# A change to a kernel

A Trainium2 kernel in raw Bass. Each change is traced through the code before it is run; then its result is given, and at the end why.

## The inputs

The reference program's inputs, by name, type and shape:

~~~text
x: float32 [8, 224, 512]
ctx_1024: float32 [8, 750, 512]
fside_1xSxS2_0: float32 [1, 224, 750]
mask_BxS2_bk0: bool [8, 750]
L0_xattn_in_proj_w: float32 [1536, 512]
L0_xattn_in_proj_b: float32 [1536]
L0_xattn_out_proj_w: float32 [512, 512]
L0_xattn_out_proj_b: float32 [512]
L0_ffn_prototypes: float32 [32, 512]
L0_ffn_B: float32 [32, 16, 512]
L0_ffn_A: float32 [32, 512, 16]
L0_ffn_bias: float32 [32, 512]
L0_ffn_temp: float32 []
~~~

## The kernel

This version passes the check below. Parts that the changes do not touch are left out, as marked.

~~~python
import itertools
import numpy as np
from contextlib import ExitStack
import concourse.bass as bass
from concourse import mybir
F32 = mybir.dt.float32
F32R = mybir.dt.float32r
U8 = mybir.dt.uint8
ALU = mybir.AluOpType
ACT = mybir.ActivationFunctionType
AX = mybir.AxisListType
P = 128
B, T, E = 8, 224, 512
S = 750
H, D = 16, 32
NP, RK = 32, 16
KT = E // P
HG = P // D
NG = H // HG
TC = 2
TW = T // TC
ST = 6
SW = S // ST
SH = (376, 374)
SO = (0, 376)
UG = HG * TC
UB = H * TC
SCALE = float(D) ** -0.5
EPS = 1e-5
FMAX = float(np.finfo(np.float32).max)
def apart(eng, passed):
    eng.sem_inc(passed, 1)
def layer_norm_stats(nc, eng, x, stats, mv, veps, sem, n, passed):
    apart(eng, passed)
    for c in range(TC):
        nc.vector.bn_stats(stats[:, c, :], x[:, c, :]).then_inc(sem, 1)
    eng.wait_ge(sem, n + 2)
    apart(eng, passed)
    for c in range(TC):
        nc.vector.bn_aggr(mv[:, c, :], stats[:, c, :]).then_inc(sem, 1)
    eng.wait_ge(sem, n + 4)
    return nc.vector.tensor_scalar(veps[:, :], mv[:, :, 1], EPS, None, ALU.add)
def rsqrt_refined(nc, eng, sd, veps, r, t, sem, n):
    nc.vector.reciprocal(r[:, :], sd[:, :]).then_inc(sem, 1)
    eng.wait_ge(sem, n + 1)
    nc.vector.tensor_tensor(t[:, 0, :], r[:, :], r[:, :], ALU.mult).then_inc(sem, 1)
    eng.wait_ge(sem, n + 2)
    nc.vector.tensor_tensor(t[:, 1, :], t[:, 0, :], veps[:, :], ALU.mult).then_inc(sem, 1)
    eng.wait_ge(sem, n + 3)
    nc.vector.tensor_scalar(t[:, 2, :], t[:, 1, :], -0.5, 1.5, ALU.mult, ALU.add).then_inc(sem, 1)
    eng.wait_ge(sem, n + 4)
    nc.vector.tensor_tensor(t[:, 3, :], t[:, 2, :], r[:, :], ALU.mult).then_inc(sem, 1)
    eng.wait_ge(sem, n + 5)
def cut(tensor, at, shape):
    flat = tensor[:, :, :].rearrange("p a b -> p (a b)")
    return flat[0:shape[0], at:at + shape[1] * shape[2]].rearrange("p (a b) -> p a b", a=shape[1])
HC = 376
HALF_AT = (0, S - HC)
K_AT = (0, 2)
UNITS = B * UB
BT = ST // 2
NSC = 3
NPB = 3
CHUNKS_AT = (20, 23, 26, 29, UB + 1, UB + 2, UB + 3, UB + 9, UB + 10, UB + 13, UB + 17, UB + 18)
EARLY = 3
OUT_AT = (8, 15, 22)
OUT_UNITS = tuple(tuple(u for u in range(first, first + 7) if u % UG != 1)[0:6] for first in OUT_AT)
SPLITS_AT = {5: 0, 11: 1, 19: 2, 26: 3}
BIASES_AT = {7: 0, 15: 1, 22: 2, 29: 3}
ATTENDED_AT = {2: 0, 9: 1, 17: 2, 24: 3}
MASKED = 2.0 ** 127
BIAS_MAX = 2.0 ** 126
KEYS, VALUES, QUERIES = "keys", "values", "queries"
KEY_TILES = [(KEYS, i) for i in range(2 * NG)]
VALUE_TILES = [(VALUES, s) for s in range(ST)]
QUERY_TILES = [(QUERIES, j) for j in range(NG // 2)]
FIRST_TILES = KEY_TILES + QUERY_TILES + VALUE_TILES
NEXT_TILES = [tile for half in range(2) for pair in itertools.zip_longest(
# ... lines 79 to 81 left out
NT = len(FIRST_TILES)
HALF_A_TILES = (2 * NG + NG // 2 + 3, 2 * NG)
STEPS = {KEYS: 3 * KT, VALUES: 3 * KT, QUERIES: 6 * KT}
WEIGHT = {KEYS: 171, VALUES: 231, QUERIES: 110}
X_AT = (4, 5)
def tiles_of(b):
    return FIRST_TILES if b == 0 else NEXT_TILES
def tile_ends(b):
    return list(itertools.accumulate(STEPS[kind] for kind, i in tiles_of(b)))
def tile_count(pos):
    b, n = divmod(pos, NT)
    kind = tiles_of(b)[n][0]
    a_batch = [k for k, i in FIRST_TILES].count(kind)
    return kind, b * a_batch + [k for k, i in tiles_of(b)[0:n + 1]].count(kind)
def step_shares(b):
    cost = [WEIGHT[kind] for kind, i in tiles_of(b) for m in range(STEPS[kind])]
    last = UB
# ... lines 99 to 111 left out
CUTS = [None] + [step_shares(b) for b in range(1, B)]
def key_staging(b, i):
    return (i % NG, i // NG) if b == 0 else (i % 2, 2 + NG * (b - 1) + i // 2)
def query_staging(b, j):
    return (1 - j, 0) if b == 0 else (0, 2 * b - 1 + j)
def ended(w, *pieces):
    b, u = w // UB + 1, w % UB
    if w < 0 or b >= B:
        return []
    cuts, ends = CUTS[b][u], tile_ends(b)
    return [(b, n) for n in range(NT) for p in pieces if cuts[p] < ends[n] <= cuts[p + 1]]
class Shared:
    def __init__(self, nc, ctx):
        def sb(name, shape, dt=F32):
            return ctx.enter_context(nc.sbuf_tensor(name, shape, dt))
# ... lines 127 to 134 left out
        self.v_first = sb("v_first", [P, ST, E])
        self.x1_first = cut(self.v_first, 0, [TW, EARLY * TC, E])
        self.at_hi = sb("at_hi", [P, KT, T], F32R)
        self.at_lo = sb("at_lo", [P, KT, T], F32R)
        self.bo_row = sb("bo_row", [TW, E])
        self.xb = sb("xb", [TW, TC, E])
        self.at_loaded = ctx.enter_context(nc.semaphore("at_loaded"))
        self.xr_loaded = ctx.enter_context(nc.semaphore("xr_loaded"))
        self.bo_loaded = ctx.enter_context(nc.semaphore("bo_loaded"))
        self.at_hi_ready = ctx.enter_context(nc.semaphore("at_hi_ready"))
        self.at_ready = ctx.enter_context(nc.semaphore("at_ready"))
        self.xb_ready = ctx.enter_context(nc.semaphore("xb_ready"))
        self.o_ready = ctx.enter_context(nc.semaphore("o_ready"))
        self.x1_ready = ctx.enter_context(nc.semaphore("x1_ready"))
        self.y2_ready = ctx.enter_context(nc.semaphore("y2_ready"))
        self.attn_stored = [ctx.enter_context(nc.semaphore(f"attn_stored{p}")) for p in range(2)]
def load_attended(eng, sh, x, attn_t, b, at_loaded, xr_loaded):
    eng.dma_start(sh.at_in, attn_t[b].rearrange("(g p) t -> p g t", p=P)).then_inc(at_loaded, 16)
    eng.dma_start(sh.x_res, x[b].rearrange("(c t) e -> t c e", c=TC)).then_inc(xr_loaded, 16)
def split_attended(eng, sh, part, at_loaded, loads, b, passed):
    hi, lo = part
    eng.wait_ge(at_loaded, 16 * loads)
    apart(eng, passed)
    eng.tensor_scalar(hi[:, :, :], sh.at_in, 1.0, 0.0, ALU.mult, ALU.add).then_inc(sh.at_hi_ready, 1)
    eng.wait_ge(sh.at_hi_ready, b + 1)
    eng.tensor_tensor(lo[:, :, :], sh.at_in, hi[:, :, :].bitcast(F32), ALU.subtract).then_inc(sh.at_ready, 1)
def add_output_bias(eng, sh, xr_loaded, loads):
    eng.wait_ge(xr_loaded, 16 * loads)
    for c in range(TC):
        last = eng.tensor_tensor(sh.xb[:, c, :], sh.x_res[:, c, :], sh.bo_row[:, :], ALU.add)
    last.then_inc(sh.xb_ready, 1)
def weave(nc, x, ctx_t, bias, mask, w_in_t, b_in, bv, b_out, scratch, attn_t, w_dram, sh):
    with ExitStack() as ctx:
        def sb(name, shape, dt=F32):
            return ctx.enter_context(nc.sbuf_tensor(name, shape, dt))
        def sem(name):
            return ctx.enter_context(nc.semaphore(name))
        def ps(name, shape):
            return ctx.enter_context(nc.psum_tensor(name, shape, F32))
# ... lines 174 to 176 left out
        NBLK = 3
        MROW = NBLK * D
# ... lines 179 to 283 left out
            def load_half(b, f):
                eng.dma_start(ctx_raw[:, :, :],
                              ctx_t[b, :, HALF_AT[f]:HALF_AT[f] + HC].rearrange("(k p) s -> p k s", p=P))\
                   .then_inc(ctx_loaded[f], 16)
            def load_x(b):
                eng.dma_start(x_in[:, :, :], x[b].rearrange("(c t) e -> t c e", c=TC)).then_inc(x_loaded, 16)
# ... lines 290 to 325 left out
            def store_attn(n):
                b, g = divmod(n, NG)
                eng.wait_ge(attn_ready, n + 1)
                eng.dma_start(attn_t[b, g * P:(g + 1) * P, :], attn[n % 2][:, :]).then_inc(attn_stored[n % 2], 16)
# ... lines 330 to 395 left out
        def _(eng):
# ... lines 397 to 400 left out
            def split(b, f, k):
                src = ctx_raw[:, k, :]
                eng.wait_ge(ctx_loaded[f], 16 * b)
                if k == 0:
                    eng.wait_ge(acc_ready, NT * (b - 1) + (HALF_A_TILES[b > 1] if f == 0 else NT))
                eng.tensor_scalar(ctx_hi[f][:, k, :], src, 1.0, 0.0, ALU.mult, ALU.add).then_inc(ctx_hi_done[f], 1)
                eng.wait_ge(ctx_hi_done[f], KT * b + k + 1)
                eng.tensor_tensor(ctx_lo[f][:, k, :], src, ctx_hi[f][:, k, :].bitcast(F32), ALU.subtract)\
                   .then_inc(ctx_ready[f], 1)
            def widen(n):
                eng.wait_ge(rsum_ready, n + 1)
                if n:
                    eng.wait_ge(out_ready, n)
                eng.tensor_copy(rsum_wide[:, :, :, :],
                                rsum[:, :].rearrange("t (c r) -> t c r", c=TC).unsqueeze(3)
                                .broadcast_to([TW, TC, HG, D])).then_inc(rsum_wide_ready, 1)
            def load_weights(i):
                j, k = divmod(i, KT)
                if i >= 2:
                    eng.wait_ge(wf_lo_done, i - 1)
                eng.dma_start(wf_stage[i % 2], w_dram[j][k * P:(k + 1) * P, :]).then_inc(wf_loaded[i % 2], 16)
            def split_weights(i):
                j, k = divmod(i, KT)
                eng.wait_ge(wf_loaded[i % 2], 16 * (i // 2 + 1))
                eng.tensor_scalar(w_hi[j][:, k, :], wf_stage[i % 2], 1.0, 0.0, ALU.mult, ALU.add)\
                   .then_inc(wf_hi_done, 1)
                eng.wait_ge(wf_hi_done, i + 1)
                eng.tensor_tensor(w_lo[j][:, k, :], wf_stage[i % 2], w_hi[j][:, k, :].bitcast(F32), ALU.subtract)\
                   .then_inc(wf_lo_done, 1)
            def root(b):
                eng.wait_ge(veps_ready, b + 1)
                eng.tensor_tensor(rstd[:, :], veps[:, :], halves[:, :], ALU.pow).then_inc(root_ready, 1)
# ... lines 433 to 502 left out
            def high_x(b, c, src):
                if b and c == 0:
                    eng.wait_ge(acc_ready, NT * (b - 1) + NT)
                eng.wait_ge(xt_ps_ready, TC * b + c + 1)
                nc.scalar.activation(xt_hi[:, :, c * TW:(c + 1) * TW],
                                     src[:, 0:KT * TW].rearrange("p (k t) -> p k t", k=KT),
                                     ACT.Copy).then_inc(xt_hi_ready, 1)
            def exp(w):
                eng.wait_ge(added, w + 1)
                nc.scalar.activation(scores[:, w % NSC, :], scores[:, w % NSC, :], ACT.Exp,
                                     bias=neg_max[:, w % UB:w % UB + 1], scale=-1.0,
                                     accum_out=sums[:, w % UB:w % UB + 1]).then_inc(exp_done, 1)
            def copy(w):
                q, h = divmod(w, HG)
                if h == 0 and q >= NPB:
                    eng.wait_ge(weigh_done, (q - NPB) // TC + 1)
                eng.wait_ge(prob_ready[1], w + 1)
                nc.scalar.activation(probs_sb[q % NPB][0:SW, h * ST + BT:(h + 1) * ST, :],
                                     prob_ps[1][0:SW, 0:BT * TW].rearrange("p (s t) -> p s t", s=BT),
                                     ACT.Copy).then_inc(prob_copied[1], 1)
            def sums_out(n):
                eng.wait_ge(out_ready, n + 1)
                nc.scalar.activation(rsum_t[:, :], out_ps[:, 256:256 + T], ACT.Copy).then_inc(rsum_t_ready, 1)
            def high_queries(k):
                eng.wait_ge(wq_loaded[k], 16)
                nc.scalar.activation(w_hi[0][:, k, :], w_stage[0][:, k, :], ACT.Copy, scale=-SCALE)\
                    .then_inc(wq_hi_ready, 1)
            def high_values(k):
                eng.wait_ge(wv_loaded[k], 16)
                nc.scalar.activation(w_hi[2][:, k, :], w_stage[2][:, k, :], ACT.Copy).then_inc(wv_hi_ready, 1)
# ... lines 533 to 579 left out
        def _(eng):
            def low_tile(b, n):
                kind, i = tiles_of(b)[n]
                src = acc[n % 2]
                if kind == KEYS:
# ... lines 585 to 587 left out
                    nc.vector.scalar_tensor_tensor(
                        k_lo[r][:, 0:SH[f]], src[:, 0:SH[f]], bias_col[:, NG + g:NG + g + 1],
                        k_hi[r][:, 0:SH[f]].bitcast(F32), ALU.add, ALU.subtract).then_inc(k_ready, 1)
                elif kind == VALUES:
                    if b >= 2:
# ... lines 593 to 600 left out
                else:
                    r, before = query_staging(b, i)
                    eng.wait_ge(q_hi_ready, NG * b + 2 * i + 2)
                    for m in range(2):
                        g = 2 * i + m
                        last = nc.vector.scalar_tensor_tensor(
                            q_lo[r][:, m, :], src[:, m * T:(m + 1) * T], nbq[:, g:g + 1],
                            q_hi[r][:, m, :].bitcast(F32), ALU.add, ALU.subtract)
                    last.then_inc(q_ready, 1)
            def low_x(b, c, src):
                eng.wait_ge(xt_hi_ready, TC * b + c + 1)
                nc.vector.tensor_tensor(xt_lo[:, :, c * TW:(c + 1) * TW],
                                        src[:, 0:KT * TW].rearrange("p (k t) -> p k t", k=KT),
                                        xt_hi[:, :, c * TW:(c + 1) * TW].bitcast(F32), ALU.subtract)\
                    .then_inc(xt_ready, 1)
            def x_stats(b, c):
                eng.wait_ge(x_loaded, 16 * (b + 1))
                nc.vector.bn_stats(stats[:, c, :], x_in[:, c, :]).then_inc(stat_step, 1)
            def x_variance(b):
                eng.wait_ge(stat_step, 2 * TC * b + TC)
                for c in range(TC):
                    nc.vector.bn_aggr(mv[:, c, :], stats[:, c, :]).then_inc(stat_step, 1)
                eng.wait_ge(stat_step, 2 * TC * (b + 1))
                nc.vector.tensor_scalar(veps[:, :], mv[:, :, 1], EPS, None, ALU.add).then_inc(veps_ready, 1)
            def residual(b, c):
                if c == 0:
                    eng.wait_ge(sh.xb_ready, b + 1)
                    eng.wait_ge(weigh_done, NG * (B - 1))
                eng.wait_ge(sh.o_ready, TC * b + c + 1)
                nc.vector.tensor_tensor(sh.x1_first[:, TC * b + c, :], acc[c][0:TW, :], sh.xb[:, c, :], ALU.add)\
                    .then_inc(sh.x1_ready, 1)
            def row_stats(c):
                eng.wait_ge(sh.x1_ready, c + 1)
                nc.vector.bn_stats(stats[:, c, :], sh.x1_first[:, c, :]).then_inc(stat_step, 1)
            def normalise_rows():
                eng.wait_ge(newton_step, 4 * B + 4)
                eng.wait_ge(wf_lo_done, len(w_dram) * KT)
                for c in range(TC):
                    last = nc.vector.tensor_scalar(sh.y2[:, c, :], sh.x1_first[:, c, :], mv[:, c, 0:1],
                                                   nwt[:, 3, c:c + 1], ALU.subtract, ALU.mult)
                last.then_inc(sh.y2_ready, 1)
            def newton(b):
                eng.wait_ge(root_ready, b + 1)
                nc.vector.tensor_tensor(nwt[:, 0, :], rstd[:, :], rstd[:, :], ALU.mult).then_inc(newton_step, 1)
                eng.wait_ge(newton_step, 4 * b + 1)
                nc.vector.tensor_tensor(nwt[:, 1, :], nwt[:, 0, :], veps[:, :], ALU.mult).then_inc(newton_step, 1)
                eng.wait_ge(newton_step, 4 * b + 2)
                nc.vector.tensor_scalar(nwt[:, 2, :], nwt[:, 1, :], -0.5, 1.5, ALU.mult, ALU.add)\
                    .then_inc(newton_step, 1)
                eng.wait_ge(newton_step, 4 * b + 3)
                nc.vector.tensor_tensor(nwt[:, 3, :], nwt[:, 2, :], rstd[:, :], ALU.mult).then_inc(newton_step, 1)
            def normalise(b, c):
                eng.wait_ge(newton_step, 4 * b + 4)
                nc.vector.tensor_scalar(x_in[:, c, :], x_in[:, c, :], mv[:, c, 0:1], nwt[:, 3, c:c + 1],
                                        ALU.subtract, ALU.mult).then_inc(xn_ready, 1)
            def low_queries(k):
                eng.wait_ge(wq_hi_ready, k + 1)
                nc.vector.scalar_tensor_tensor(w_lo[0][:, k, :], w_stage[0][:, k, :], -SCALE,
                                               w_hi[0][:, k, :].bitcast(F32), ALU.mult, ALU.subtract)\
                    .then_inc(wq_ready, 1)
            def low_values(k):
                eng.wait_ge(wv_hi_ready, k + 1)
                nc.vector.tensor_tensor(w_lo[2][:, k, :], w_stage[2][:, k, :], w_hi[2][:, k, :].bitcast(F32),
                                        ALU.subtract).then_inc(wv_ready, 1)
            def negate_bias(c):
                eng.wait_ge(bias_loaded, 16)
                nc.vector.tensor_scalar(neg_bias[:, c, :], neg_bias[:, c, :], -1.0, BIAS_MAX, ALU.mult, ALU.min)\
                    .then_inc(bias_ready, 1)
            def add(w):
                if w >= NSC:
                    eng.wait_ge(prob_ready[1], w - NSC + 1)
                eng.wait_ge(score_ready, w + 1)
                at = 786 * (w % 2)
                nc.vector.tensor_tensor_reduce(
                    out=scores[:, w % NSC, :], in0=score_ps[:, at:at + S], in1=neg_bias[:, w // HG % TC, :],
                    scale=1.0, scalar=FMAX, op0=ALU.add, op1=ALU.min,
                    accum_out=neg_max[:, w % UB:w % UB + 1]).then_inc(added, 1)
            def copy(w):
                q, h = divmod(w, HG)
                if h == 0 and q >= NPB:
                    eng.wait_ge(weigh_done, (q - NPB) // TC + 1)
                eng.wait_ge(prob_ready[0], w + 1)
                nc.vector.tensor_copy(probs_sb[q % NPB][0:SW, h * ST:h * ST + BT, :],
                                      prob_ps[0][0:SW, 0:BT * TW].rearrange("p (s t) -> p s t", s=BT))\
                    .then_inc(prob_copied[0], 1)
            def invert(n):
                eng.wait_ge(exp_done, UG * (n + 1))
                if n:
                    eng.wait_ge(rsum_wide_ready, n)
                g = n % NG
                nc.vector.reciprocal(rsum[:, :], sums[:, g * UG:(g + 1) * UG]).then_inc(rsum_ready, 1)
            def output(n):
                eng.wait_ge(rsum_t_ready, n + 1)
                eng.wait_ge(attn_stored[n % 2], 1 + 16 * (n // 2))
                nc.vector.tensor_tensor(attn[n % 2][:, :], out_ps[:, 0:T], rsum_t[:, :], ALU.mult)\
                    .then_inc(attn_ready, 1)
# ... lines 697 to 699 left out
            for k in range(KT):
                eng.wait_ge(wk_hi_ready, k + 1)
                nc.vector.tensor_tensor(w_lo[1][:, k, :], w_stage[1][:, k, :], w_hi[1][:, k, :].bitcast(F32),
                                        ALU.subtract).then_inc(wk_ready, 1)
                eng.wait_ge(ctx_hi_done[0], k + 1)
                nc.vector.tensor_tensor(ctx_lo[0][:, k, :], ctx_raw[:, k, :], ctx_hi[0][:, k, :].bitcast(F32),
                                        ALU.subtract).then_inc(ctx_ready[0], 1)
            eng.wait_ge(bias_col_loaded, 16)
            nc.vector.tensor_scalar(nbq[:, :], bias_col[:, 0:NG], -SCALE, None, ALU.mult).then_inc(nbq_ready, 1)
            eng.wait_ge(nbq_ready, 1)
            for n in range(NT):
# ... lines 711 to 722 left out
                if n < 2:
                    for k in range(2 * n, 2 * n + 2):
                        eng.wait_ge(ctx_hi_done[1], k + 1)
                        nc.vector.tensor_tensor(ctx_lo[1][:, k, :], ctx_raw_b[:, k, :],
                                                ctx_hi[1][:, k, :].bitcast(F32), ALU.subtract)\
                            .then_inc(ctx_ready[1], 1)
                if n in (2, 2 * NG + 4):
# ... lines 730 to 789 left out
        def _(eng):
# ... lines 791 to 793 left out
            PASSES = ((0, 0), (0, 1), (1, 0))
            def project_steps(b, m0, m1):
                first = 0
                for n, (kind, i) in enumerate(tiles_of(b)):
# ... lines 798 to 832 left out
                    first = end
            def project_out(n, m0, m1):
                for m in range(m0, m1):
                    c, r = divmod(m, 3 * NG)
                    k, (a, d) = r // 3, PASSES[r % 3]
                    if m == 0:
                        eng.wait_ge(sh.at_ready, n + 1)
                    if r == 0:
                        if n == 0:
                            kind, count = tile_count(NT * B - TC + c)
                            eng.wait_ge(evacuated[kind], count)
                        else:
                            eng.wait_ge(sh.x1_ready, TC * (n - 1) + c + 1)
                    last = nc.tensor.matmul(acc[c][0:TW, :], at_part[n % 2][a][:, k, c * TW:(c + 1) * TW],
                                            w_part[d][0][:, k, :], start=(r == 0), stop=(r == 3 * NG - 1))
                    if r == 3 * NG - 1:
                        last.then_inc(sh.o_ready, 1)
            def turn_x(b, c, dst):
                eng.wait_ge(xn_ready, TC * b + c + 1)
                for k in range(KT):
                    last = nc.tensor.transpose(dst[:, k * TW:(k + 1) * TW], x_in[:, c, k * P:(k + 1) * P],
                                               ident[0:TW, 0:TW])
                last.then_inc(xt_ps_ready, 1)
# ... lines 856 to 872 left out
            def turn(w, j):
                if j == 0:
                    eng.wait_ge(exp_done, w + 1)
                if w:
                    eng.wait_ge(prob_copied[j], w)
                for s in range(BT):
                    last = nc.tensor.transpose(prob_ps[j][0:SW, s * TW:(s + 1) * TW],
                                               scores[:, w % NSC, (BT * j + s) * SW:(BT * j + s + 1) * SW],
                                               ident[0:TW, 0:TW])
                last.then_inc(prob_ready[j], 1)
# ... lines 883 to 896 left out
            def turn_sums(n):
                eng.wait_ge(rsum_wide_ready, n + 1)
                for c in range(TC):
                    last = nc.tensor.transpose(out_ps[:, 256 + c * TW:256 + (c + 1) * TW],
                                               rsum_wide[:, c, :, :].rearrange("t r d -> t (r d)"),
                                               ident[0:TW, 0:TW])
                last.then_inc(out_ready, 1)
# ... lines 904 to 915 left out
            for w in range(UNITS + 2):
# ... lines 917 to 932 left out
                for n, step in out:
                    project_out(n, step, step + 2)
                if w < UNITS:
                    turn(w, 1)
                project_steps(b + 1, m[2], m[3])
                for n, step in out:
                    project_out(n, step + 2, step + 4)
                if u % UG == 1 and w > UG:
                    weigh(w // UG - 1)
                    turn_sums(w // UG - 1)
def finish(nc, x, attn_t, protos, protos_t, f_bias, temp, out, sh):
    with ExitStack() as ctx:
        def sb(name, shape, dt=F32):
            return ctx.enter_context(nc.sbuf_tensor(name, shape, dt))
        def sem(name):
            return ctx.enter_context(nc.semaphore(name))
        def ps(name, shape):
            return ctx.enter_context(nc.psum_tensor(name, shape, F32))
        PM = P // RK
        MT = NP // PM
# ... lines 953 to 958 left out
        p2 = sb("p2", [NP, 1])
        bst_raw = sb("bst_raw", [P, E])
        bst_hi = sb("bst_hi", [P, E], F32R)
        bst = sb("bst", [P, E], F32R)
        temp_col = sb("temp_col", [TW, 1])
        t_neg = sb("t_neg", [TW, 1])
# ... lines 965 to 968 left out
        at_ready, xb_ready = sh.at_ready, sh.xb_ready
        x1 = sb("x1", [TW, B - EARLY, TC, E])
        y2 = sh.y2
        yt_hi = sb("yt_hi", [P, KT, T], F32R)
# ... lines 973 to 990 left out
        wt = sb("wt", [TW, 2, TC])
        pick = sb("pick", [TW, 2, TC, NP])
        route = sb("route", [TW, TC, NP])
        route_st = sb("route_st", [TW, TC, 4, NP], F32R)
        route_wide = sb("route_wide", [TW, TC, NP, RK])
        route_t = sb("route_t", [P, T], F32R)
        h_sb = sb("h_sb", [P, MT, T])
        gated = sb("gated", [P, MT, T])
        g_hi = sb("g_hi", [P, MT, T], F32R)
        g_lo = sb("g_lo", [P, MT, T], F32R)
        y_out = [sb(f"y_out{c}", [TW, E]) for c in range(TC)]
        big = [ps(f"big{c}", [P, 512]) for c in range(TC)]
        tr = [ps(f"tr{c}", [P, 512]) for c in range(TC)]
        dot_ps = ps("dot_ps", [P, 512])
        route_ps = ps("route_ps", [P, 512])
        h_ps = [ps(f"h_ps{j}", [P, 512]) for j in range(2)]
        pt_loaded = sem("pt_loaded")
        protos_loaded = sem("protos_loaded")
        small_loaded = sem("small_loaded")
        bst_ready = sem("bst_ready")
        small_step = sem("small_step")
        small_ready = sem("small_ready")
        pt_ready = sem("pt_ready")
        p2_ready = sem("p2_ready")
        passed = sem("passed3")
        at_more_loaded = sem("at_more_loaded")
        xr_more_loaded = sem("xr_more_loaded")
        iota_ready = sem("iota_ready")
        o_ready, x1_ready, y2_ready = sh.o_ready, sh.x1_ready, sh.y2_ready
        ln_step = sem("ln_step3")
        veps_ready = sem("veps_ready3")
        sd_ready = sem("sd_ready3")
        x2_ready = sem("x2_ready")
        yt_ps_ready = sem("yt_ps_ready")
        yt_hi_ready = sem("yt_hi_ready")
        yt_ready = sem("yt_ready")
        dot_ps_ready = sem("dot_ps_ready")
        dot_ready = sem("dot_ready")
        dot_t_ready = sem("dot_t_ready")
        d2_ready = sem("d2_ready")
        dist_ready = sem("dist_ready")
# ... lines 1032 to 1051 left out
        TOPS = 10
        LAST = B - 1
        block = ctx.enter_context(nc.Block())
        @block.sync
        def _(eng):
            for started in (*y_stored,):
                eng.sem_inc(started, 1)
            def store(b):
                for c in range(TC):
                    eng.wait_ge(y_ready, 1 + TC * b + c + 1)
                    eng.dma_start(out[b, c * TW:(c + 1) * TW, :], y_out[c][:, :]).then_inc(y_stored[c], 16)
            eng.dma_start(pt_stage[:, :, :], protos_t.rearrange("(k p) n -> p k n", p=P)).then_inc(pt_loaded, 16)
            eng.dma_start(protos_sb[:, :], protos).then_inc(protos_loaded, 16)
            for r in range(4):
                eng.dma_start(bst_raw[r * NP:(r + 1) * NP, :], f_bias).then_inc(small_loaded, 16)
            eng.dma_start(temp_col[:, :], temp.partition_broadcast(TW)).then_inc(small_loaded, 16)
            for b in range(B):
                store(b)
# ... lines 1070 to 1072 left out
        def _(eng):
            eng.iota(iota[:, :], [[1, NP]], 0, 0, allow_small_or_imprecise_dtypes=True).then_inc(iota_ready, 1)
            def load(b):
                eng.wait_ge(at_ready, b)
                eng.wait_ge(xb_ready, b)
                load_attended(eng, sh, x, attn_t, b, at_more_loaded, xr_more_loaded)
            def split(b):
                eng.wait_ge(o_ready, TC * b)
                eng.wait_ge(y2_ready, b - EARLY)
                split_attended(eng, sh, (at_hi, at_lo), at_more_loaded, b - EARLY, b, passed)
                eng.wait_ge(x1_ready, TC * b)
                add_output_bias(eng, sh, xr_more_loaded, b - EARLY)
            for p in range(2):
                eng.wait_ge(sh.attn_stored[p], 1 + 16 * B * NG // 2)
            for b in range(EARLY + 1, B):
                load(b)
                split(b)
        @block.scalar
        def _(eng):
            for started in (wide_ready, g_hi_ready, x2_ready):
                eng.sem_inc(started, 1)
            def deviation(b):
                eng.wait_ge(veps_ready, b)
                nc.scalar.activation(sd[:, :], veps[:, :], ACT.Sqrt).then_inc(sd_ready, 1)
            def norm(b):
                eng.wait_ge(y2_ready, b + 1)
                for c in range(TC):
                    eng.wait_ge(yt_ps_ready, TC * b + c + 1)
                    nc.scalar.activation(yt_hi[:, :, c * TW:(c + 1) * TW],
                                         tr[c][:, 0:KT * TW].rearrange("p (k t) -> p k t", k=KT),
                                         ACT.Copy).then_inc(yt_hi_ready, 1)
                for c in range(TC):
                    eng.wait_ge(x2_ready, 1 + TC * b + c)
                    nc.scalar.activation(squares[:, :], y2[:, c, :], ACT.Square,
                                         accum_out=x2[:, c:c + 1]).then_inc(x2_ready, 1)
            def copy_h(b, j):
                eng.wait_ge(h_ps_ready, 2 * b + j + 1)
                nc.scalar.activation(h_sb[:, 2 * j:2 * j + 2, :],
                                     h_ps[j][:, 0:2 * T].rearrange("p (m t) -> p m t", m=2),
                                     ACT.Copy).then_inc(h_ready, 1)
            def distance_root(b):
                eng.wait_ge(d2_ready, b + 1)
                nc.scalar.activation(dist[:, :, :], d2[:, :, :], ACT.Sqrt).then_inc(dist_ready, 1)
            def second_weight(b):
                eng.wait_ge(gap_ready, b + 1)
                nc.scalar.activation(ez[:, :], gap[:, :], ACT.Exp, scale=inv_t[:, 0:1]).then_inc(ez_ready, 1)
            def widen_route(b):
                eng.wait_ge(route_ready, b + 1)
                nc.scalar.activation(route_wide[:, :, :, :],
                                     route[:, :, :].unsqueeze(3).broadcast_to([TW, TC, NP, RK]),
                                     ACT.Copy).then_inc(wide_ready, 1)
            def route_turned(b):
                eng.wait_ge(route_ps_ready, 1 + b + 1)
                nc.scalar.activation(route_t[:, :], route_ps[:, 0:T], ACT.Copy).then_inc(route_t_ready, 1)
            def experts(b):
                eng.wait_ge(gated_ready, b + 1)
                nc.scalar.activation(g_hi[:, :, :], gated[:, :, :], ACT.Copy).then_inc(g_hi_ready, 1)
            norm(0)
            eng.wait_ge(pt_loaded, 16)
            nc.scalar.activation(pt_hi[:, :, :], pt_stage[:, :, :], ACT.Copy).then_inc(small_step, 1)
            eng.wait_ge(protos_loaded, 16)
            nc.scalar.activation(proto_squares[:, :], protos_sb[:, :], ACT.Square, accum_out=p2[:, :])\
                .then_inc(p2_ready, 1)
            eng.wait_ge(p2_ready, 1)
            deviation(1)
            eng.wait_ge(small_loaded, 16 * 5)
            nc.scalar.activation(bst_hi[:, :], bst_raw[:, :], ACT.Copy).then_inc(bst_ready, 1)
            distance_root(0)
            eng.wait_ge(small_ready, 1)
            second_weight(0)
            copy_h(0, 0)
            copy_h(0, 1)
            widen_route(0)
            norm(1)
            for b in range(LAST):
                projecting = b + EARLY + 2 < B
                route_turned(b)
                experts(b)
                if b + 2 < B:
                    deviation(b + 2)
                if not projecting:
                    copy_h(b + 1, 0)
                distance_root(b + 1)
                second_weight(b + 1)
                if projecting:
                    copy_h(b + 1, 0)
                copy_h(b + 1, 1)
                widen_route(b + 1)
                if b + 2 < B:
                    norm(b + 2)
            eng.wait_ge(y_ps_ready, TC * (LAST - 1) + 1)
            for c in range(TC):
                eng.wait_ge(tail_gated, c + 1)
                if c == 1:
                    eng.wait_ge(y_ps_ready, TC * LAST)
                nc.scalar.activation(g_hi[:, :, c * TW:(c + 1) * TW], gated[:, :, c * TW:(c + 1) * TW], ACT.Copy)\
                    .then_inc(tail_g_hi, 1)
            route_turned(LAST)
        @block.vector
        def _(eng):
            for started in (y_ready,):
                eng.sem_inc(started, 1)
            def small_first():
                eng.wait_ge(small_step, 1)
                nc.vector.tensor_tensor(pt_lo[:, :, :], pt_stage[:, :, :], pt_hi[:, :, :].bitcast(F32), ALU.subtract)\
                    .then_inc(pt_ready, 1)
            def small_later():
                eng.wait_ge(bst_ready, 1)
                for r in range(4):
                    rows = slice(r * NP, (r + 1) * NP)
                    if r % 2 == 0:
                        nc.vector.tensor_copy(bst[rows, :], bst_hi[rows, :].bitcast(F32))
                    else:
                        nc.vector.tensor_tensor(bst[rows, :], bst_raw[rows, :], bst_hi[rows, :].bitcast(F32),
                                                ALU.subtract)
                nc.vector.tensor_scalar(t_neg[:, :], temp_col[:, :], -1.0, 0.1, ALU.mult, ALU.max)\
                    .then_inc(small_step, 1)
                eng.wait_ge(small_step, 2)
                nc.vector.tensor_tensor(t_abs[:, :], temp_col[:, :], t_neg[:, :], ALU.max).then_inc(small_step, 1)
                eng.wait_ge(small_step, 3)
                nc.vector.reciprocal(inv_t[:, :], t_abs[:, :]).then_inc(small_ready, 1)
                eng.wait_ge(iota_ready, 1)
            def residual(b, c):
                if c == 0:
                    eng.wait_ge(xb_ready, b + 1)
                eng.wait_ge(o_ready, TC * b + c + 1)
                nc.vector.tensor_tensor(x1_of(b)[:, c, :], big[c][0:TW, :], xb[:, c, :], ALU.add)\
                    .then_inc(x1_ready, 1)
            def x1_of(b):
                return sh.x1_first[:, TC * b:TC * (b + 1), :] if b < EARLY else x1[:, b - EARLY, :, :]
            def norm(b):
                eng.wait_ge(x1_ready, TC * (b + 1))
                layer_norm_stats(nc, eng, x1_of(b), stats, mv, veps, ln_step, 9 * (b - 1), passed)\
                    .then_inc(veps_ready, 1)
            def normalise(b):
                eng.wait_ge(sd_ready, b)
                rsqrt_refined(nc, eng, sd, veps, rstd, nwt, ln_step, 9 * (b - 1) + 4)
                eng.wait_ge(x2_ready, 1 + TC * b)
                for c in range(TC):
                    last = nc.vector.tensor_scalar(y2[:, c, :], x1_of(b)[:, c, :], mv[:, c, 0:1],
                                                   nwt[:, 3, c:c + 1], ALU.subtract, ALU.mult)
                last.then_inc(y2_ready, 1)
            def yt_low(b):
                for c in range(TC):
                    eng.wait_ge(yt_hi_ready, TC * b + c + 1)
                    nc.vector.tensor_tensor(yt_lo[:, :, c * TW:(c + 1) * TW],
                                            tr[c][:, 0:KT * TW].rearrange("p (k t) -> p k t", k=KT),
                                            yt_hi[:, :, c * TW:(c + 1) * TW].bitcast(F32), ALU.subtract)\
                        .then_inc(yt_ready, 1)
            def routing_dot(b):
                eng.wait_ge(dot_ps_ready, b + 1)
                nc.vector.tensor_scalar(dot[:, :], dot_ps[0:NP, 0:T], -2.0, p2[:, 0:1], ALU.mult, ALU.add)\
                    .then_inc(dot_ready, 1)
            def routing(b):
                n = TOPS * b
                eng.wait_ge(dot_t_ready, b + 1)
                eng.wait_ge(x2_ready, 1 + TC * (b + 1))
                for c in range(TC):
                    last = nc.vector.tensor_scalar(d2[:, c, :], dot_ps[0:TW, 256 + c * NP:256 + (c + 1) * NP],
                                                   x2[:, c:c + 1], 0.0, ALU.add, ALU.max)
                last.then_inc(d2_ready, 1)
                eng.wait_ge(dist_ready, b + 1)
                nc.vector.tensor_scalar(near[:, :, :], dist[:, :, :], -1.0, None, ALU.mult).then_inc(top_step, 1)
                eng.wait_ge(top_step, n + 1)
                apart(eng, passed)
                for c in range(TC):
                    nc.vector.max(top[:, c, :], near[:, c, :]).then_inc(top_step, 1)
                eng.wait_ge(top_step, n + 3)
                nc.vector.tensor_tensor(gap[:, :], top[:, :, 1], top[:, :, 0], ALU.subtract).then_inc(gap_ready, 1)
                for c in range(TC):
                    nc.vector.max_index(top_at[:, c, :], top[:, c, :], near[:, c, :]).then_inc(top_step, 1)
                eng.wait_ge(top_step, n + 5)
                nc.vector.tensor_copy(top_f[:, :, :], top_at[:, :, 0:2]).then_inc(top_step, 1)
            def routing_weights(b):
                n = TOPS * b
                eng.wait_ge(ez_ready, b + 1)
                nc.vector.tensor_scalar(ez1[:, :], ez[:, :], 1.0, None, ALU.add).then_inc(top_step, 1)
                eng.wait_ge(top_step, n + 7)
                nc.vector.reciprocal(wt[:, 0, :], ez1[:, :]).then_inc(top_step, 1)
                eng.wait_ge(top_step, n + 8)
                nc.vector.tensor_tensor(wt[:, 1, :], wt[:, 0, :], ez[:, :], ALU.mult).then_inc(top_step, 1)
                eng.wait_ge(top_step, n + 9)
                for j in range(2):
                    for c in range(TC):
                        last = nc.vector.tensor_scalar(pick[:, j, c, :], iota[:, :], top_f[:, c, j:j + 1],
                                                       wt[:, j, c:c + 1], ALU.is_equal, ALU.mult)
                last.then_inc(top_step, 1)
                eng.wait_ge(top_step, n + 10)
                eng.wait_ge(wide_ready, 1 + b)
                nc.vector.tensor_tensor(route[:, :, :], pick[:, 0, :, :], pick[:, 1, :, :], ALU.add)\
                    .then_inc(route_ready, 1)
                eng.wait_ge(route_ready, b + 1)
                eng.wait_ge(route_ps_ready, 1 + b)
                two = [TW, TC, 2, NP]
                nc.vector.tensor_copy(route_st[:, :, 0:2, :], route[:, :, :].unsqueeze(2).broadcast_to(two))\
                    .then_inc(route_st_ready, 1)
                eng.wait_ge(route_st_ready, 2 * b + 1)
                nc.vector.tensor_tensor(route_st[:, :, 2:4, :], route[:, :, :].unsqueeze(2).broadcast_to(two),
                                        route_st[:, :, 0:2, :].bitcast(F32), ALU.subtract)\
                    .then_inc(route_st_ready, 1)
            def gate(b):
                eng.wait_ge(h_ready, 2 * b + 2)
                eng.wait_ge(g_hi_ready, 1 + b)
                for c in range(TC):
                    eng.wait_ge(wide_ps_ready, TC * b + c + 1)
                    last = nc.vector.tensor_tensor(gated[:, :, c * TW:(c + 1) * TW],
                                                   big[c][:, 0:MT * TW].rearrange("p (m t) -> p m t", m=MT),
                                                   h_sb[:, :, c * TW:(c + 1) * TW], ALU.mult)
                last.then_inc(gated_ready, 1)
            def gated_low(b):
                eng.wait_ge(g_hi_ready, 1 + b + 1)
                nc.vector.tensor_tensor(g_lo[:, :, :], gated[:, :, :], g_hi[:, :, :].bitcast(F32), ALU.subtract)\
                    .then_inc(g_ready, 1)
            def result(b, c):
                eng.wait_ge(y_ps_ready, TC * b + c + 1)
                eng.wait_ge(y_stored[c], 1 + 16 * b)
                nc.vector.tensor_tensor(y_out[c][:, :], h_ps[c][0:TW, :], x1_of(b)[:, c, :], ALU.add)\
                    .then_inc(y_ready, 1)
            def tail_gate(c):
                eng.wait_ge(h_ready, 2 * LAST + 2)
                eng.wait_ge(wide_ps_ready, TC * LAST + c + 1)
                nc.vector.tensor_tensor(gated[:, :, c * TW:(c + 1) * TW],
                                        big[c][:, 0:MT * TW].rearrange("p (m t) -> p m t", m=MT),
                                        h_sb[:, :, c * TW:(c + 1) * TW], ALU.mult).then_inc(tail_gated, 1)
            def tail_low(c):
                eng.wait_ge(tail_g_hi, c + 1)
                nc.vector.tensor_tensor(g_lo[:, :, c * TW:(c + 1) * TW], gated[:, :, c * TW:(c + 1) * TW],
                                        g_hi[:, :, c * TW:(c + 1) * TW].bitcast(F32), ALU.subtract)\
                    .then_inc(tail_g, 1)
            yt_low(0)
            small_first()
            norm(1)
            residual(EARLY, 0)
            residual(EARLY, 1)
            eng.wait_ge(p2_ready, 1)
            routing_dot(0)
            normalise(1)
            small_later()
            routing(0)
            residual(EARLY + 1, 0)
            residual(EARLY + 1, 1)
            routing_weights(0)
            yt_low(1)
            for b in range(LAST):
                ahead = b + EARLY + 2
                if b:
                    result(b - 1, 1)
                gate(b)
                routing_dot(b + 1)
                if b + 2 < B:
                    norm(b + 2)
                gated_low(b)
                if ahead < B:
                    residual(ahead, 0)
                routing(b + 1)
                if ahead < B:
                    residual(ahead, 1)
                if b + 2 < B:
                    normalise(b + 2)
                routing_weights(b + 1)
                result(b, 0)
                if b + 2 < B:
                    yt_low(b + 2)
            tail_gate(0)
            tail_gate(1)
# ... lines 1338 to 1343 left out
        def _(eng):
            for started in (route_ps_ready,):
                eng.sem_inc(started, 1)
            def three_passes(out_ap, left, right, tiles, first=True, last=True):
                n = 0
                for k in range(tiles):
                    for a, c in ((0, 0), (0, 1), (1, 0)):
                        ins = nc.tensor.matmul(out_ap, left(a, k), right(c, k), start=(first and n == 0),
                                               stop=(last and n == 3 * tiles - 1))
                        n += 1
                return ins
            def w_of(j):
                return lambda a, k: (w_hi, w_lo)[a][j][:, k, :]
            def project_out(b, c):
                if c == 0:
                    eng.wait_ge(at_ready, b + 1)
                if b > EARLY:
                    eng.wait_ge(x1_ready, TC * (b - 1) + c + 1)
                if b > EARLY + 1:
                    eng.wait_ge(gated_ready, b - EARLY - 1)
                three_passes(big[c][0:TW, :], lambda a, k: (at_hi, at_lo)[a][:, k, c * TW:(c + 1) * TW], w_of(0), NG)\
                    .then_inc(o_ready, 1)
            def transpose_y(b):
                eng.wait_ge(y2_ready, b + 1)
                for c in range(TC):
                    for k in range(KT):
                        last = nc.tensor.transpose(tr[c][:, k * TW:(k + 1) * TW], y2[:, c, k * P:(k + 1) * P],
                                                   ident[0:TW, 0:TW])
                    last.then_inc(yt_ps_ready, 1)
            def distances(b):
                eng.wait_ge(yt_ready, TC * (b + 1))
                three_passes(dot_ps[0:NP, 0:T], lambda a, k: (pt_hi, pt_lo)[a][:, k, :],
                             lambda c, k: (yt_hi, yt_lo)[c][:, k, :], KT).then_inc(dot_ps_ready, 1)
            def down(b, j, m):
                if m == 0:
                    if b >= 2:
                        eng.wait_ge(y_ready, 1 + TC * (b - 2) + j + 1)
                    if b == 1:
                        eng.wait_ge(h_ready, j + 1)
                tile = 2 * j + m
                last = three_passes(h_ps[j][:, m * T:(m + 1) * T],
                                    lambda a, k: (w_hi, w_lo)[a][1][:, k, tile * P:(tile + 1) * P],
                                    lambda c, k: (yt_hi, yt_lo)[c][:, k, :], KT)
                if m == 1:
                    last.then_inc(h_ps_ready, 1)
            def transpose_dot(b):
                eng.wait_ge(dot_ready, b + 1)
                apart(eng, passed)
                for c in range(TC):
                    last = nc.tensor.transpose(dot_ps[0:TW, 256 + c * NP:256 + (c + 1) * NP],
                                               dot[:, c * TW:(c + 1) * TW], ident[0:NP, 0:NP])
                last.then_inc(dot_t_ready, 1)
            def transpose_routes(b):
                eng.wait_ge(wide_ready, 1 + b + 1)
                for c in range(TC):
                    if b < LAST:
                        eng.wait_ge(x1_ready, TC * min(b + EARLY + 1, LAST) + c + 1)
                    else:
                        eng.wait_ge(gated_ready, LAST)
                    for m in range(MT):
                        last = nc.tensor.transpose(
                            big[c][:, m * TW:(m + 1) * TW],
                            route_wide[:, c, m * PM:(m + 1) * PM, :].rearrange("t n r -> t (n r)"),
                            ident[0:TW, 0:TW])
                    last.then_inc(wide_ps_ready, 1)
                eng.wait_ge(route_st_ready, 2 * b + 2)
                for c in range(TC):
                    last = nc.tensor.transpose(route_ps[:, c * TW:(c + 1) * TW],
                                               route_st[:, c, :, :].rearrange("t r n -> t (r n)").bitcast(F32),
                                               ident[0:TW, 0:TW])
                last.then_inc(route_ps_ready, 1)
            def up(b, c, m0=0, m1=MT):
                if m0 == 0:
                    if b < LAST:
                        eng.wait_ge(h_ready, 2 * (b + 1) + c + 1)
                        eng.wait_ge(g_ready, b + 1)
                    else:
                        eng.wait_ge(y_ready, 1 + TC * (LAST - 1) + c + 1)
                        eng.wait_ge(tail_g, c + 1)
                three_passes(h_ps[c][0:TW, :],
                             lambda a, k: (g_hi, g_lo)[a][:, m0 + k, c * TW:(c + 1) * TW],
                             lambda a, k: (w_hi, w_lo)[a][2][:, m0 + k, :], m1 - m0, first=(m0 == 0), last=False)
                if m1 == MT:
                    eng.wait_ge(route_t_ready, b + 1)
                    nc.tensor.matmul(h_ps[c][0:TW, :], route_t[:, c * TW:(c + 1) * TW], bst[:, :],
                                     start=False, stop=True).then_inc(y_ps_ready, 1)
            transpose_y(0)
            for c in range(TC):
                project_out(EARLY, c)
            eng.wait_ge(pt_ready, 1)
            distances(0)
            down(0, 0, 0)
            transpose_dot(0)
            for c in range(TC):
                project_out(EARLY + 1, c)
            down(0, 0, 1)
            down(0, 1, 0)
            down(0, 1, 1)
            transpose_y(1)
            eng.wait_ge(small_ready, 1)
            for b in range(LAST):
                ahead = b + EARLY + 2
                transpose_routes(b)
                distances(b + 1)
                if ahead < B:
                    project_out(ahead, 0)
                    transpose_dot(b + 1)
                    project_out(ahead, 1)
                    down(b + 1, 0, 0)
                else:
                    down(b + 1, 0, 0)
                    transpose_dot(b + 1)
                down(b + 1, 0, 1)
                down(b + 1, 1, 0)
                down(b + 1, 1, 1)
                up(b, 0)
                if b + 2 < B:
                    transpose_y(b + 2)
                    up(b, 1)
                else:
                    up(b, 1, 0, 2)
                    transpose_routes(LAST)
                    up(b, 1, 2, MT)
            for c in range(TC):
                up(LAST, c)
def build(nc, x, ctx_t, bias, mask, w_in_t, b_in, bv, w_out_t, b_out, protos, protos_t, fb_t, fa_t, f_bias, temp,
          out):
    scratch = {
        "q": nc.dram_tensor("q_parts", [B, 2, E, T], F32, kind="Internal").ap(),
        "k": nc.dram_tensor("k_parts", [B, 2, E, S], F32, kind="Internal").ap(),
        "v": nc.dram_tensor("v_all", [B, NG, SW, ST, P], F32, kind="Internal").ap(),
        "mask": nc.dram_tensor("mask_rows", [B, S], F32, kind="Internal").ap(),
    }
    attn_t = nc.dram_tensor("attn_t", [B, E, T], F32, kind="Internal").ap()
# ... lines 1478 to 1481 left out
def kernel(**inputs):
# ... lines 1483 to 1505 left out
    for name, a in laid.items():
        a = np.ascontiguousarray(a)
        arrays[f"in_{name}"] = a
        args.append(nc.dram_tensor(f"in_{name}", a.shape, mybir.dt.from_np(a.dtype), kind="ExternalInput").ap())
    out = nc.dram_tensor("out", (B, T, E), F32, kind="ExternalOutput").ap()
# ... lines 1511 to 1514 left out
~~~

## The check

Each version is built for the chip and then run in the instruction-level simulator with its race detector on. The run must end, and the outputs must be finite and agree with the reference within bounds. A version can fail by a data race, a semaphore race, a deadlock, NaN or inf, wrong values, a read of memory that it has not written, or a refusal by the build. The simulator fills memory that was never written with NaN and refuses most reads of bytes that still belong to an earlier tile. The race detector takes semaphore waits and drains, with what follows from them, as order. Queue order serves between TensorE's matmuls and transposes, except in the row-tile case below; on another engine it does not order a compute instruction's write after an earlier compute instruction's read, whatever the distance. It also counts as data races, when nothing orders them, two engines on one PSUM bank and 32-partition quadrant, reads included; two matmuls from different row tiles of one tiling mode into one bank and quadrant; and two Pool instructions in which different Q7 cores both read or both write the same 16 partitions, the cores being counted from each operand's start partition. A wait on an engine's compute instruction covers its earlier compute instructions. Most reads of SBUF or PSUM bytes last written under another tensor's name are refused, padding included.

## Change 1, to the kernel above

~~~diff
--- before.py
+++ after.py
@@ -1008,6 +1008,7 @@
         protos_loaded = sem("protos_loaded")
         small_loaded = sem("small_loaded")
         bst_ready = sem("bst_ready")
+        bst_parts_ready = sem("bst_parts_ready")
         small_step = sem("small_step")
         small_ready = sem("small_ready")
         pt_ready = sem("pt_ready")
@@ -1094,13 +1095,14 @@
             def deviation(b):
                 eng.wait_ge(veps_ready, b)
                 nc.scalar.activation(sd[:, :], veps[:, :], ACT.Sqrt).then_inc(sd_ready, 1)
-            def norm(b):
+            def yt_high(b):
                 eng.wait_ge(y2_ready, b + 1)
                 for c in range(TC):
                     eng.wait_ge(yt_ps_ready, TC * b + c + 1)
                     nc.scalar.activation(yt_hi[:, :, c * TW:(c + 1) * TW],
                                          tr[c][:, 0:KT * TW].rearrange("p (k t) -> p k t", k=KT),
                                          ACT.Copy).then_inc(yt_hi_ready, 1)
+            def row_squares(b):
                 for c in range(TC):
                     eng.wait_ge(x2_ready, 1 + TC * b + c)
                     nc.scalar.activation(squares[:, :], y2[:, c, :], ACT.Square,
@@ -1127,7 +1129,8 @@
             def experts(b):
                 eng.wait_ge(gated_ready, b + 1)
                 nc.scalar.activation(g_hi[:, :, :], gated[:, :, :], ACT.Copy).then_inc(g_hi_ready, 1)
-            norm(0)
+            yt_high(0)
+            row_squares(0)
             eng.wait_ge(pt_loaded, 16)
             nc.scalar.activation(pt_hi[:, :, :], pt_stage[:, :, :], ACT.Copy).then_inc(small_step, 1)
             eng.wait_ge(protos_loaded, 16)
@@ -1138,12 +1141,13 @@
             eng.wait_ge(small_loaded, 16 * 5)
             nc.scalar.activation(bst_hi[:, :], bst_raw[:, :], ACT.Copy).then_inc(bst_ready, 1)
             distance_root(0)
+            copy_h(0, 0)
             eng.wait_ge(small_ready, 1)
             second_weight(0)
-            copy_h(0, 0)
+            yt_high(1)
             copy_h(0, 1)
             widen_route(0)
-            norm(1)
+            row_squares(1)
             for b in range(LAST):
                 projecting = b + EARLY + 2 < B
                 route_turned(b)
@@ -1159,7 +1163,8 @@
                 copy_h(b + 1, 1)
                 widen_route(b + 1)
                 if b + 2 < B:
-                    norm(b + 2)
+                    yt_high(b + 2)
+                    row_squares(b + 2)
             eng.wait_ge(y_ps_ready, TC * (LAST - 1) + 1)
             for c in range(TC):
                 eng.wait_ge(tail_gated, c + 1)
@@ -1176,15 +1181,18 @@
                 eng.wait_ge(small_step, 1)
                 nc.vector.tensor_tensor(pt_lo[:, :, :], pt_stage[:, :, :], pt_hi[:, :, :].bitcast(F32), ALU.subtract)\
                     .then_inc(pt_ready, 1)
-            def small_later():
+            def bias_parts():
                 eng.wait_ge(bst_ready, 1)
                 for r in range(4):
                     rows = slice(r * NP, (r + 1) * NP)
                     if r % 2 == 0:
-                        nc.vector.tensor_copy(bst[rows, :], bst_hi[rows, :].bitcast(F32))
+                        last = nc.vector.tensor_copy(bst[rows, :], bst_hi[rows, :].bitcast(F32))
                     else:
-                        nc.vector.tensor_tensor(bst[rows, :], bst_raw[rows, :], bst_hi[rows, :].bitcast(F32),
-                                                ALU.subtract)
+                        last = nc.vector.tensor_tensor(bst[rows, :], bst_raw[rows, :], bst_hi[rows, :].bitcast(F32),
+                                                       ALU.subtract)
+                last.then_inc(bst_parts_ready, 1)
+            def temperature():
+                eng.wait_ge(small_loaded, 16 * 5)
                 nc.vector.tensor_scalar(t_neg[:, :], temp_col[:, :], -1.0, 0.1, ALU.mult, ALU.max)\
                     .then_inc(small_step, 1)
                 eng.wait_ge(small_step, 2)
@@ -1307,12 +1315,13 @@
             eng.wait_ge(p2_ready, 1)
             routing_dot(0)
             normalise(1)
-            small_later()
+            temperature()
             routing(0)
+            routing_weights(0)
+            yt_low(1)
             residual(EARLY + 1, 0)
             residual(EARLY + 1, 1)
-            routing_weights(0)
-            yt_low(1)
+            bias_parts()
             for b in range(LAST):
                 ahead = b + EARLY + 2
                 if b:
@@ -1434,17 +1443,19 @@
             distances(0)
             down(0, 0, 0)
             transpose_dot(0)
-            for c in range(TC):
-                project_out(EARLY + 1, c)
             down(0, 0, 1)
             down(0, 1, 0)
             down(0, 1, 1)
             transpose_y(1)
-            eng.wait_ge(small_ready, 1)
+            for c in range(TC):
+                project_out(EARLY + 1, c)
+            distances(1)
+            eng.wait_ge(bst_parts_ready, 1)
             for b in range(LAST):
                 ahead = b + EARLY + 2
                 transpose_routes(b)
-                distances(b + 1)
+                if b:
+                    distances(b + 1)
                 if ahead < B:
                     project_out(ahead, 0)
                     transpose_dot(b + 1)
~~~

### Trace

1. The hunks in order.
   - A new semaphore `bst_parts_ready`.
   - Scalar `norm` is split into `yt_high` (reads tr[c], writes yt_hi) and `row_squares` (y2 to squares and x2).
   - The scalar start becomes `yt_high(0)`, `row_squares(0)`.
   - Scalar prologue: `copy_h(0, 0)` moves before the `small_ready` wait, `yt_high(1)` before `copy_h(0, 1)`; `row_squares(1)` stays last.
   - The loop calls both halves in the old order.
   - `small_later` becomes `bias_parts` (bst) and `temperature` (t_neg, t_abs, inv_t), the latter with its own `small_loaded` wait.
   - Vector prologue: `temperature`, `routing(0)`, `routing_weights(0)`, `yt_low(1)`, `residual(4, 0/1)`, `bias_parts`.
   - Tensor prologue: `project_out(4, c)` moves after `transpose_y(1)`, then `distances(1)`; the wait on `small_ready` becomes `bst_parts_ready`, and the loop skips `distances(1)`.

2. Can the new orders form a cycle?
   - Tensor: `transpose_y(0)`, `project_out(3)`, `distances(0)`, `down(0,0,0)`, then `transpose_dot(0)`, which needs dot_ready 1 from `routing_dot(0)`. That precedes all moved vector work. The three remaining `down(0, ...)` have no b==0 wait.
   - `transpose_y(1)` needs y2_ready 2 from `normalise(1)`, which needs sd_ready 1 (`deviation(1)`, unmoved) and x2_ready 3 (`row_squares(0)`).
   - Vector `routing(0)` needs dist_ready 1; scalar `distance_root(0)` still precedes `copy_h(0, 0)`. That copy needs h_ps_ready 1 from `down(0,0,1)`, which depends only on steps above. `second_weight(0)` then needs small_ready 1, produced before `routing(0)`, and gap_ready 1.
   - `routing_weights(0)` needs ez_ready 1, which follows. `yt_low(1)` needs yt_hi_ready 3 and 4 from `yt_high(1)`, which needs yt_ps_ready 3 and 4.
   - `project_out(4, c)` needs at_ready 5 and x1_ready 7+c. Pool's `split(4)` needs o_ready 8, y2_ready 1 and x1_ready 8, all from batch 3 or earlier. `residual(4, c)` needs o_ready 9+c; tensor issues those matmuls before it blocks in `distances(1)`.
   - `distances(1)` needs yt_ready 4, issued by vector before `residual(4)`. `bias_parts` needs bst_ready 1, long issued.
   The chain runs forward everywhere.

3. Does `distances(1)`, now early, hit dot_ps while it is in use? It writes `dot_ps[0:NP, 0:T]`. Vector reads that bank in `routing_dot(0)` and in `routing(0)` at columns 256 up. The wait `yt_ready, TC * (b + 1)` = 4 is met only by `yt_low(1)`, later on vector than both reads, so both are covered. The start flag clears bits in the bank; the transposed columns were already consumed. `transpose_dot(1)` next writes there after dot_ready 2. No two engines meet in the bank.

4. `routing_dot(1)` waits for dot_ps_ready 2, which now comes before `transpose_routes(0)`. What did the old position cover besides the data?
   - It writes `dot`, read by `transpose_dot(0)`; `routing(0)` had waited for dot_t_ready 1.
   - After it come norm(2), `gated_low(0)` and `residual(5, 0)`. stats is protected by the ln_step waits. mv and nwt were read by `normalise(1)`, whose y2_ready 2 reached scalar and came back through yt_hi_ready in `yt_low(1)`.
   - `route` is rewritten in `routing_weights(1)` after same-engine reads for route_st. `routing(1)` first waits for dot_t_ready 2, from `transpose_dot(1)`, behind `transpose_routes(0)`, which waited for route_st_ready 2. That supplies the order.

5. yt_hi and yt_lo: `yt_high(1)` overwrites what `distances(0)` and four `down(0, ...)` read. Its wait is yt_ps_ready 3, incremented by the last transpose of `transpose_y(1)` for c=0, which follows `down(0,1,1)`. The Trainium skill's TensorE page states that MATMULs complete in program order, so the reads are over. `yt_low(1)` inherits this through yt_hi_ready. The next overwrite, `yt_high(2)`, follows `transpose_y(2)`, behind `distances(1)` and all `down(1, ...)`.
   The tr banks: `transpose_y(1)` waits y2_ready 2, after `yt_low(0)` on vector, which had itself waited for scalar's reads. Scalar reads of tr[c] precede vector's through yt_hi_ready.

6. x2 and y2 after the split. Could `row_squares(1)` overwrite x2 while `routing(0)` reads it? Before it stands `widen_route(0)`, with `wait_ge(route_ready, b + 1)` = 1, from vector after `routing(0)`. Its own waits are x2_ready 3 and 4, so squares and x2 are ordered with batch 0. It reads y2 after `yt_high(1)` waited y2_ready 2. `normalise(2)` waits for x2_ready 5, so both squares of batch 1 are complete; the reads of y2 by `transpose_y(1)` are covered by yt_ps_ready through yt_hi_ready. The later batches keep the old instruction sequence.

7. The h_ps banks: `copy_h(0, 0)` reads h_ps[0] after `down(0,0,1)`; tensor then writes h_ps[1], another bank. `down(1,0,0)` waits h_ready 1 and `down(1,1,0)` h_ready 2. The h_ready order is still j=0, then j=1. `transpose_dot(0)` between two `down` groups writes dot_ps, and the first half of h_ps[0] is already a finished group. The K=32 transposes and K=128 groups in dot_ps are separated by waits, so no row-tile question arises there.

8. The big banks: `project_out(4, c)` waits x1_ready 7+c, `residual(3, c)`'s increment. `transpose_routes(0)` waits x1_ready 9+c, after `residual(4, c)`. `gate(0)` waits for wide_ps_ready. `project_out(5, c)` needs gated_ready 1. Pool's rewriting of at_hi for batch 5 waits for o_ready 10, and of xb for x1_ready 10, so moving `project_out(4)` later only delays it.

9. `temperature` no longer passes through bst_ready. temp_col is the fifth small DMA, and `wait_ge(small_loaded, 16 * 5)` = 80 is the total of all five, so it cannot be met by a partial set. small_step: scalar's increment is 1, already awaited by vector in `small_first`; t_neg makes 2, t_abs 3. Each wait has one possible set of increments. The retained `iota_ready` wait is in `temperature`, ahead of `pick`.

10. bst: four vector writes at partitions 0, 32, 64, 96, inputs and outputs in matching quadrants, so no cross-quadrant pair arises. The last one's increment covers the earlier three. bst_raw is covered by small_loaded, bst_hi by bst_ready. The first read of bst is the bias matmul in `up(0, 0)`, behind `wait_ge(bst_parts_ready, 1)`. Dropping tensor's small_ready wait loses nothing, since `bias_parts` is later on vector. `temp_col` and inv_t are not tensor operands.

11. `routing_weights(0)` directly after `routing(0)`: wt, pick, route and route_st have their first writes here; wide_ready 1 and route_ps_ready 1 are the starting increments. top_step 7 includes the copy of top_f. The x1 writes by `residual(4)` touch slots that nothing reads yet.

12. One more semaphore, no memory growth, no new operand kind. Lines 1032 to 1051 and 1338 to 1343 are left out; the verdict rests on the printed ones. The riskiest new access is the early write of dot_ps by `distances(1)`, closed by its wait for yt_ready 4, which vector reaches only after `routing(0)`. Nothing found stands open; the forecast is a pass.

Verdict before the run: it passes the check (chance of passing: 93 in 100).

### Result

The version passed the check. It also gave the right result on a Trainium2 chip.

## Why change 1 passed

A near version failed with a data race:

~~~text
RaceCondition: Single-core race (core 0)
READ(yt_hi) without proper synchronization with prior op WRITE(yt_hi) which is Activation instruction #686, but this READ is only synchronized with Activation instructions through #683.
Prior Instruction I-12241 : ACT Activation wait:S[yt_ps_ready]>=3 out=[dt.float32r@yt_hi_set:[[896, 128], [224, 4], [1, 112]]] in=[dt.float32@tr0_set:[[512, 128], [1, 448]], 0, 1, 0] func=ActivationFunctionType.Copy  update:S[yt_hi_ready]++1
[cut]
~~~

From that version to this one:

~~~diff
--- before.py
+++ after.py
@@ -1142,11 +1142,11 @@
             nc.scalar.activation(bst_hi[:, :], bst_raw[:, :], ACT.Copy).then_inc(bst_ready, 1)
             distance_root(0)
-            yt_high(1)
+            copy_h(0, 0)
             eng.wait_ge(small_ready, 1)
             second_weight(0)
+            yt_high(1)
+            copy_h(0, 1)
+            widen_route(0)
             row_squares(1)
-            copy_h(0, 0)
-            widen_route(0)
-            copy_h(0, 1)
             for b in range(LAST):
                 projecting = b + EARLY + 2 < B
@@ -1318,7 +1318,7 @@
             temperature()
             routing(0)
+            routing_weights(0)
             yt_low(1)
             residual(EARLY + 1, 0)
-            routing_weights(0)
             residual(EARLY + 1, 1)
             bias_parts()
@@ -1444,10 +1444,10 @@
             down(0, 0, 0)
             transpose_dot(0)
+            down(0, 0, 1)
+            down(0, 1, 0)
+            down(0, 1, 1)
             transpose_y(1)
             for c in range(TC):
                 project_out(EARLY + 1, c)
-            down(0, 0, 1)
-            down(0, 1, 0)
-            down(0, 1, 1)
             distances(1)
             eng.wait_ge(bst_parts_ready, 1)
~~~

The easiest place to break is the overwrite of `yt_hi` by `yt_high(1)`. Batch 0's halves are still operands of `distances(0)` and the four `down(0, ...)` calls, and `yt_high(1)` waits for `yt_ps_ready` 3 and 4, which `transpose_y(1)` raises. That count stands for "batch 0's reads are over" only if all four calls precede `transpose_y(1)` on the tensor queue. Here they do: `down(0, 0, 1)`, `down(0, 1, 0)` and `down(0, 1, 1)` come just before it. The TensorE page says that matmuls complete in program order, so count 3 covers their reads. `yt_low(1)` inherits this through `yt_hi_ready`.

The near version issued those three calls after `transpose_y(1)` and `project_out(EARLY + 1, c)`. Its message names the c=0 write of `yt_high(1)`: a write to `yt_hi` with `S[yt_ps_ready]>=3`, input `tr0`. The reading instruction is cut off; it is likely a matmul of `down(0, 0, 1)`, which would meet batch 1's values in a buffer it needs from batch 0, with no wait on that write. The deciding rule is that a count releases a buffer only for reads issued before its increment. It follows from the code's waits and the page's completion order, and the message confirms the unordered pair's write.

The trace in hindsight. The forecast was right. Step 5 decided it: it takes the wait at `yt_ps_ready` 3 and notes that the increment "follows `down(0,1,1)`", the exact order that the near version lacks. Step 12 names `dot_ps` as the riskiest access, while the near run broke on `yt_hi`; both were closed in the trace. Recounted: `yt_ready` 4, `x2_ready` 3 to 5, `o_ready` 9+c, `x1_ready` 9+c, `small_loaded` 80 and `small_step` 1, 2, 3 all agree with the code. The pass settles for the simulator the doubts about a cycle and about the early `distances(1)`. The correct chip run shows a right result there.

To carry over. When matmul groups or a transpose move on the tensor queue, list every later overwrite released by that transpose's semaphore, and check that each matmul still reading the old data is issued before the increment.
